# A change to a kernel

A Trainium2 kernel in raw Bass. Each change is traced through the code before it is run; then its result is given, and at the end why.

## The inputs

From the reference program:

~~~python
kernel_name = 'mk_flamingo_gated_d2_seqx_r2_f53e9f'
~~~

The reference program's inputs, by name, type and shape:

~~~text
x: float32 [8, 512, 512]
ctx_1024: float32 [8, 120, 512]
mask_BxS2_ik0: int32 [8, 120]
g_xattn: float32 [2]
g_ffn: float32 [2]
L0_xattn_W_q: float32 [512, 512]
L0_xattn_W_k: float32 [512, 512]
L0_xattn_W_v: float32 [512, 512]
L0_xattn_W_o: float32 [512, 512]
L0_ffn_Wc: float32 [512, 32, 4]
L0_ffn_bc: float32 [32, 4]
L0_ffn_W1: float32 [32, 4, 512, 32]
L0_ffn_b1: float32 [32, 4, 32]
L0_ffn_W2: float32 [32, 4, 512, 32]
L0_ffn_b2: float32 [32, 4, 512]
L1_xattn_Wq: float32 [512, 512]
L1_xattn_bq: float32 [512]
L1_xattn_Wk: float32 [512, 512]
L1_xattn_bk: float32 [512]
L1_xattn_Wv: float32 [512, 512]
L1_xattn_bv: float32 [512]
L1_xattn_Wo: float32 [512, 512]
L1_xattn_bo: float32 [512]
L1_ffn_W_r: float32 [512, 512]
L1_ffn_W_k: float32 [512, 512]
L1_ffn_W_v: float32 [512, 512]
L1_ffn_mu_r: float32 [512]
L1_ffn_mu_k: float32 [512]
~~~

## The kernel

This version passes the check below. Parts that the changes do not touch are left out, as marked.

~~~python
from collections import namedtuple
from contextlib import ExitStack
import concourse.bass as bass
import numpy as np
from concourse import mybir
ALU = mybir.AluOpType
ACT = mybir.ActivationFunctionType
AX = mybir.AxisListType
F32 = mybir.dt.float32
F32R = mybir.dt.float32r
I32 = mybir.dt.int32
P = 128
B, T, D = 8, 512, 512
S2 = 120
H, DK = 16, 32
C = D // P
NT = T // P
HJ = P // DK
ES, EF, G = 128, 32, 32
NG = B * T // G
GB = T // G
GT = P // G
NTILE = B * NT
EJ = P // EF
EK = ES // EJ
EPS = 1e-5
SCALE = 1.0 / float(np.sqrt(np.float32(DK)))
BIG = 1e30
RG = 2
RING = 8
def f(ap):
    return ap.bitcast(F32)
# ... lines 33 to 45 stand in the diff
FFN_ROOMS = [("a1_wqh", (0, 16 * KB), "f_wh0 f_wl0"), ("a1_pr", (0, 16 * KB), "f_wh1 f_wl1"),
             ("a1_rp", (0, 32 * KB), "f_x4"), ("a1_xn", (0, 8 * KB), "f_mix"), ("a1_permb", (0, 8 * KB), "f_xn"),
             ("a1_x", (2 * X_SPAN, 8 * KB), "f_dif"), ("a1_x", (X_SPAN, 8 * KB), "f_xmkh"),
             ("a1_xth", (-32, 16 * KB + 32), "f_xt f_xmkl"), ("a1_qh", (0, 8 * KB), "f_xmrh"),
             ("a1_ql", (0, 8 * KB), "f_xmrl"), ("a1_bc", (0, 16 * KB), "f_wh2 f_wl2"),
             ("a1_woh", (0, 16 * KB), "f_kh f_kl"), ("a1_ath", (0, 8 * KB), "f_th"), ("a1_atl", (0, 8 * KB), "f_ka f_kk"),
             ("a1_pvs", (0, 4 * KB), "f_tmp"), ("e_b1", (0, 400), "f_mu f_gate f_stats f_mv f_mark f_ve f_rstd")]
HALF = B // 2
Engines = namedtuple("Engines", "sync gpsimd scalar vector tensor")
# ... lines 55 to 61 stand in the diff
Behind = namedtuple("Behind", "load act dve pe")
Front = namedtuple("Front", "cleared half_written written groups_read spare_banks banks")
Prepared = namedtuple("Prepared", "load_x load_weight load_constants high_parts low_parts tanh_gate power first_token "
                                  "mixes_low transposed mixes_high norm_first mixes_first transposes banks_back")
class Place:
    def __init__(self, nc, start, end):
        self.nc, self.here, self.end, self.at = nc, start, end, {}
    def __call__(self, name, shape, dt=F32):
        at = -(-self.here // 32) * 32
        self.here = at + 4 * int(np.prod(shape[1:]))
        assert self.here <= self.end, (name, self.here - self.end)
        self.at[name] = at
        return self.nc.alloc_sbuf_tensor_at(name, shape, dt, offset=at)
    def over(self, name, shape, other, dt=F32):
        return self.nc.alloc_sbuf_tensor_at(name, shape, dt, offset=self.at[other])
class Steps:
    def __init__(self, eng, sem, base=0):
        self.eng, self.sem, self.base, self.n = eng, sem, base, 0
# ... lines 80 to 82 left out
    def link(self, ins):
        self.count(ins)
        self.eng.wait_ge(self.sem, self.base + self.n)
# ... lines 86 to 108 left out
def keys_and_values(nc, sb, sem, bank, ctx_t, weights, biases, mask, mask_t, x, kh_d, kl_d, v_d, norms_d, following):
# ... lines 110 to 113 left out
    w_hl = [(sb(f"kv_wh{i}", [P, C, D], F32R), sb(f"kv_wl{i}", [P, C, D], F32R)) for i in range(3)]
    wh, wl = [a for a, _ in w_hl], [a for _, a in w_hl]
    raw = [sb.over(f"kv_raw{i}", [P, C, D], f"kv_wl{i}") for i in range(3)]
    ch, cl, craw = sb("kv_ch", [P, C, N], F32R), sb("kv_cl", [P, C, N], F32R), sb("kv_craw", [P, C, N])
    held, dropped = sb("kv_held", [P, N]), sb("kv_dropped", [P, N])
    fill = held
    kh, kl = sb("kv_kh", [P, NK, HALF], F32R), sb("kv_kl", [P, NK, HALF], F32R)
    vo = sb("kv_vo", [S2, NV, D + 1])
    bk, bv, bv_hl, low_row = sb("kv_bk", [P, C]), sb("kv_bv", [2, D]), sb("kv_bv_hl", [2, D], F32R), sb("kv_low_row", [2, 1])
    one, ones = sb("kv_one", [2, S2]), sb("kv_ones", [2, S2], F32R)
    mcol_i, vm = sb("kv_mcol_i", [S2, B], I32), sb("kv_vm", [S2, B])
    share, empty, mean = sb("kv_share", [P, B]), sb("kv_empty", [P, B]), sb("kv_mean", [P, C, B])
    stats, mv, mark = sb("kv_stats", [P, NT, 6]), sb("kv_mv", [P, NT, 2]), sb("kv_mark", [P, 1])
    ve, mhalf, norms = sb("kv_ve", [P, NT]), sb("kv_mhalf", [P, NT]), sb("kv_norms", [P, B, 2, NT])
    xb, mask_i = sb("kv_xb", [P, NX, NT, D]), sb("kv_mask_i", [P, N], I32)
# ... lines 129 to 145 left out
    def sync(sp):
# ... lines 147 to 153 left out
        def store_k(lay, u):
            n, m, half = 8 * lay + u, u // 2, u % 2
            rows, cols = slice(m * P, (m + 1) * P), slice(half * HALF, (half + 1) * HALF)
# ... lines 157 to 174 left out
        for n, (lay, kind, u) in enumerate(units):
# ... lines 176 to 199 left out
            if n == 23:
                for stored in norm_st[1:3]:
                    sp.wait_ge(stored, 16)
# ... lines 203 to 210 left out
    def gpsimd(pool):
        steps = Steps(pool, pchain)
        pool.memset(mhalf[:, :], -0.5)
        pool.memset(vo[:, :, D:D + 1], 1.0)
# ... lines 215 to 227 left out
    def scalar(act):
# ... lines 229 to 236 left out
        for n, (lay, kind, u) in enumerate(units):
# ... lines 238 to 242 left out
            if kind == "v" and lay:
# ... lines 244 to 246 left out
                act.activation(vo[:, k, D:D + 1], vm[:, u:u + 1], ACT.Copy)
                act.activation(vo[:, k, 0:D], bank[n % NB][0:S2, :], ACT.Copy, scale=vm[:, u:u + 1]).then_inc(v_done, 1)
            else:
                act.wait_ge(full[n % NB], n // NB + 1)
                if kind == "v":
# ... lines 252 to 254 left out
                    act.activation(vo[:, k, 0:D], bank[n % NB][0:S2, :], ACT.Copy).then_inc(v_done, 1)
# ... lines 256 to 268 left out
    def vector(dve):
# ... lines 270 to 274 left out
        def mask_tables():
# ... lines 276 to 278 left out
            steps.link(dve.tensor_reduce(share[:, :], held[:, :].rearrange("p (b s) -> p b s", s=S2), AX.X, ALU.add))
# ... lines 280 to 286 left out
        def norm(j):
# ... lines 288 to 300 left out
            dve.tensor_scalar(ve[:, :], mv[:, :, 1], EPS, None, ALU.add).then_inc(ve_done, 1)
        low_parts(wh[SLOT[0]], wl[SLOT[0]], raw[SLOT[0]], 0)
        low_parts(ch, cl, craw, C)
        for n, (lay, kind, u) in enumerate(units):
# ... lines 305 to 311 left out
            if kind == "k":
# ... lines 313 to 315 left out
                if lay:
                    dve.scalar_tensor_tensor(out=kl[:, k, :], in0=src[:, 0:HALF], scalar=bk[:, u // 2:u // 2 + 1],
                                             in1=f(kh[:, k, :]), op0=ALU.add, op1=ALU.subtract).then_inc(k_lo, 1)
                else:
                    dve.tensor_tensor(kl[:, k, :], src[:, 0:HALF], f(kh[:, k, :]), ALU.subtract).then_inc(k_lo, 1)
            if n == BIAS:
# ... lines 322 to 325 left out
                dve.scalar_tensor_tensor(out=bv_hl[:, :], in0=f(bv_hl[:, :]), scalar=low_row[:, 0:1], in1=bv[:, :],
                                         op0=ALU.mult, op1=ALU.add).then_inc(bv_done, 1)
# ... lines 328 to 331 left out
            if n in MEANS:
                for c in MEANS[n]:
                    ins = dve.tensor_reduce(mean[:, c], craw[:, c].rearrange("p (b s) -> p b s", s=S2), AX.X, ALU.add)
                steps.link(ins)
                of = slice(MEANS[n][0], MEANS[n][-1] + 1)
                steps.link(dve.tensor_tensor(mean[:, of], mean[:, of],
                                             share[:, :].unsqueeze(1).broadcast_to([P, len(MEANS[n]), B]), ALU.mult))
            if n in FILLS:
# ... lines 340 to 345 left out
                dve.tensor_tensor(craw[:, c], craw[:, c], fill[:, :], ALU.add).then_inc(filled, 1)
# ... lines 347 to 359 left out
    def tensor(pe):
        for n, (lay, kind, u) in enumerate(units):
# ... lines 362 to 368 left out
            if kind == "k":
                m, half = u // 2, u % 2
                cols = slice(half * HALF, (half + 1) * HALF)
# ... lines 372 to 380 left out
            else:
                cols = slice(u * S2, (u + 1) * S2)
# ... lines 383 to 393 left out
class Tiles:
    def __init__(self, nc, before, rooms):
        self.nc, self.rooms, self.places = nc, rooms, {}
        self.before = {name: at for place in before for name, at in place.at.items()}
    @property
    def at(self):
        return {name: at for place in self.places.values() for name, at in place.at.items()}
# ... lines 401 to 407 left out
    def over(self, name, shape, other, dt=F32):
        return self.nc.alloc_sbuf_tensor_at(name, shape, dt, offset=self.at[other])
class Uses:
    def __init__(self, before, turn, last, after=(), first=None):
        self.before, self.turn, self.last, self.after = before, turn, last, after
        self.first = turn if first is None else first
    def n(self, i, kind, k):
# ... lines 415 to 417 left out
        at = [x for x, name in enumerate(names) if name == kind][k]
        if i is None:
            return at
        at += len(self.before)
        if known and i == 0:
            return at
        if known and i == B:
            return at + len(self.first) + len(self.turn) * (B - 2) + len(self.last)
        return i * len(self.turn) + (at + len(self.first) - len(self.turn))
def attention(nc, lay, io, early, late, sem, eight, after, front=None, turned_place=None):
    route, merge = lay == 0, lay == 1
    if route:
        S = Uses(["score"], ["score"] * 3 + ["bc"] + ["max"] * C + ["score"], ["score"] * 3 + ["bc"])
# ... lines 431 to 436 left out
        S = Uses(["score"], ["score"] * 3 + ["ln1", "bc"] + ["max"] * C + ["score"],
                 ["score"] * 3 + ["bc"])
# ... lines 439 to 449 left out
    shapes = dict(
        wqh=([P, C, D], F32R), wql=([P, C, D], F32R), woh=([P, C, D], F32R), wol=([P, C, D], F32R),
        kl=([P, C, S2], F32R), mpick=([P, C, S2], F32R), kbd=([P, C, HJ * S2], F32R), vals=([S2, D + 1], F32),
# ... lines 453 to 457 left out
        xn=([P, NT, D], F32), x=([P, XS, NT, D] if route else [P, XS, X_SPAN // 4], F32), xr=([P, C, T], F32), mr=([P, 2 * T], F32), wch=([P, C, ES], F32R),
        wcl=([P, C, ES], F32R), bcol=([P, 1], F32), tie=([P, G], F32), lg=([P, T], F32), gmax=([P, GB], F32),
        perm=([P, T], F32), chosen=([P, NT, ES], F32), bq=([P, C], F32), bo=([P, D], F32), b2h=([ES, D], F32R), b2s=([ES, D], F32),
        b2l=([ES, D], F32R), rp=([ES, NT, GT, D], F32), permb=([ES, T], F32R), sums=([S2, H, DK], F32),
# ... lines 462 to 468 left out
    if route:
        allot(early, "wqh wql kl mpick kbd vals pick bc mx xr wch wcl bcol tie nstats nmv nmark nve nn mt " + small)
        allot(late, "qh ql xth xtl woh wol pr ath atl pvs rs rx lg gmax perm chosen xn x")
# ... lines 472 to 479 left out
    raw_q, raw_o = early.over(n_("raw_q"), [P, C, D], n_("wql")), late.over(n_("raw_o"), [P, C, D], n_("wol"))
    if merge:
        xs = xs[:, :, 0:NT * D].rearrange("p x (t d) -> p x t d", d=D)
    place_of = lambda j: j % XS if route else (j + 2) % XS
    if route:
# ... lines 485 to 487 left out
        raw_c = early.over(n_("raw_c"), [P, C, ES], n_("wcl"))
        sums = pick
    else:
        bq, bo, b2h, b2l, b2s, rp, permb, sums = (tile[n] for n in "bq bo b2h b2l b2s rp permb sums".split())
        b2 = early.over(n_("b2"), [ES, D], n_("b2l"))
    blank = xr[:, 0, :] if route else late.over(n_("blank"), [P, C * P], n_("bc"))[:, :]
    picks = blank[:, 0:C * S2].rearrange("p (c s) -> p c s", c=C)
    xn_0 = None if route else late.over(n_("xn_0"), [P, NT, D], n_("ql"))
# ... lines 496 to 498 left out
    x_in, x_st = sem(n_("x_in")), sem(n_("x_st"))
# ... lines 500 to 509 left out
    if route:
        xr_in, xn_st, perm_st, chosen_st = (sem(n_(s)) for s in ("xr_in", "xn_st", "perm_st", "chosen_st"))
# ... lines 512 to 522 left out
    prior = lambda i: None if first_turn(i) else i - 1
    ahead_by = lambda i, n: not isinstance(i, int) or i < B - n
    def turns(eng, turn, last=1, begin=2 if route else 1):
        for i in range(begin):
            turn(i)
        with eng.Fori(begin, B - last) as i:
# ... lines 529 to 534 left out
    def load_x(sp, j, sem_=x_in):
# ... lines 536 to 647 left out
    def low_parts(eng, i):
        hi, lo, raw = ((wqh, wql, raw_q), (woh, wol, raw_o))[i]
        for c in range(C):
            eng.wait_ge(w_hi[i], c + 1)
            eng.tensor_tensor(lo[:, c], raw[:, c], f(hi[:, c]), ALU.subtract).then_inc(w_lo[i], 1)
# ... lines 653 to 675 left out
    def turned(i, c):
        if i is not None:
            return f"s{c}", S.n(i, "ln1", 0)
        return FOUR[c][0], FOUR[c][1].n(None, "ln1", 0)
    def load_behind(sp, u):
# ... lines 681 to 696 left out
            sp.dma_start(bo[:, :], io["bo"].partition_broadcast(P)).then_inc(bo_in, 16)
        if u == 22:
            for k, uses in TW:
                sp.wait_ge(full[k], uses.n(None, "merge", 1) + 1)
            load_perm(sp, 1)
            for t in range(NT):
                load_experts(sp, 1, t)
        if u == 24:
            load_x(sp, 1)
# ... lines 706 to 715 stand in the diff
                load_x(sp, j, x_first[j])
        else:
            for q in range(4):
                front.written(sp, q)
            load_output_weight(sp)
            front.groups_read(sp, 3)
            sp.dma_start(b2s[:, :], io["b2"]).then_inc(b2_in, 16)
        def store_normed(i):
            sp.dma_start(tokens(io["xn_out"][i - 1]), xn[:, :, :]).then_inc(xn_st, 16)
        def store_perm(i):
            sp.wait_ge(permed, i)
            sp.dma_start(io["perm"][:, bass.ds((i - 1) * T, T)], perm[:, :]).then_inc(perm_st, 16)
# ... lines 728 to 730 left out
        def turn(i):
            last, tail = last_turn(i), route and not first_turn(i)
            ahead = not last and not (isinstance(i, int) and i == B - 2)
            if route and last:
                for k, uses in WV:
                    sp.wait_ge(full[k], uses.n(B - 2, "q", 1) + 1)
                sp.wait_ge(xn_st, 16 * (B - 2))
                sp.wait_ge(chosen_st, 16 * (B - 2))
                sp.wait_ge(x_st, 16 * (B - 3))
                after[0].load_ahead(sp, 0)
            if merge and last:
                for k, uses in WV:
                    sp.wait_ge(full[k], uses.n(B - 2, "q", 1) + 1)
                sp.wait_ge(x_st, 16 * (B - 2))
# ... lines 745 to 772 left out
            if route and ahead_by(i, XS - 1):
                if tail:
                    sp.wait_ge(x_st, 16 * i)
# ... lines 776 to 779 left out
            if merge and ahead:
                if not first_turn(i):
                    sp.wait_ge(x_st, 16 * i)
# ... lines 783 to 799 left out
            sp.dma_start(tokens(io["x_out"][i]), xs[:, place_of(i)]).then_inc(x_st, 16)
        sp.wait_ge(const, 4)
        turns(sp, turn, XS - 1 if route else 2, 2)
        if route:
# ... lines 804 to 806 left out
            sp.wait_ge(xn_st, 16 * B)
# ... lines 808 to 811 left out
            sp.wait_ge(perm_st, 16 * B)
        sp.wait_ge(x_st, 16 * B)
    def gpsimd(pool):
# ... lines 815 to 821 left out
        def add_bias(j):
            pool.wait_ge(normed, NT * (j + 1))
            for t in range(NT):
                pool.tensor_tensor(xs[:, place_of(j), t], xs[:, place_of(j), t], bo[:, :], ALU.add)\
                    .then_inc(bo_added, 1)
        def add_experts_bias(j, ts):
            if isinstance(j, int) and j == 2 and 0 in ts:
                pool.wait_ge(b2_in, 16)
            for t in ts:
                pool.wait_ge(rp_in[t], 16 * GT * (j + 1))
                for a in range(GT):
                    pool.tensor_tensor(rp[:, t, a], rp[:, t, a], b2s[:, :], ALU.add).then_inc(rp_biased, 1)
        def weigh_sums(i):
            pool.wait_ge(v_in, 16 * (i + 1))
            pool.tensor_tensor(sums[:, :, :].rearrange("s h r -> s (h r)"), pick[:, :, :].rearrange("s h r -> s (h r)"),
                               v[:, D:D + 1].broadcast_to([S2, H * DK]), ALU.mult).then_inc(sums_done, 1)
# ... lines 838 to 883 left out
    def scalar(act, step_of=None):
        def turned_high(i, cs):
            for c in cs:
                k, use = turned(i, c)
# ... lines 888 to 984 left out
                after[0].high_parts(act, 1)
                after[0].mixes_high(act, 0, 1)
                after[0].high_parts(act, 2)
        def behind(act, p):
            if p == 20:
                act.wait_ge(front.cleared, 1)
            if p == 22:
                act.wait_ge(w_in[2], 16)
# ... lines 993 to 999 stand in the diff
            if p in QUERIES_AT:
                queries(None, (QUERIES_AT.index(p),))
            if p == ROWS_AT:
                negated_max(None)
        if step_of is not None:
            return behind(act, step_of)
        turns(act, turn, 2 if route else 1)
        if route:
            every = range(4)
            after[0].evict_act(act, 0, 0, every)
            after[0].evict_act(act, 0, 1, every)
            second_norm(B, (0, 1))
            after[0].evict_act(act, 0, 2, every)
            second_norm(B, (2, 3))
            after[0].evict_act(act, 0, 3, every)
            after[0].evict_act(act, 0, 4, every)
# ... lines 1016 to 1022 stand in the diff
            steps.count(dve.memset(mark[:, t:t + 1], 0.0))
            return dve.bn_stats(stats[:, t, :], x[:, t, :])
        def variance(steps, count, ins):
            steps.link(ins)
            steps.count(dve.memset(mark[:, NT:NT + 1], 0.0))
            for t in range(NT):
                ins = dve.bn_aggr(mv[:, t, :], stats[:, t, :])
            steps.link(ins)
            if not (isinstance(count, int) and count == 0):
                dve.wait_ge(rstd_done, count)
            dve.tensor_scalar(ve[:, :], mv[:, :, 1], EPS, None, ALU.add).then_inc(ve_done, 1)
# ... lines 1034 to 1043 left out
        def later_variance(i):
# ... lines 1045 to 1053 left out
            dve.tensor_scalar(nve[:, :], nmv[:, :, 1], EPS, None, ALU.add).then_inc(nve_done, 1)
        NCHAIN = 4
        def apply(x, count, to=xn):
            if route and not (isinstance(count, int) and count == 0):
                dve.wait_ge(xn_st, 16 * count)
# ... lines 1059 to 1062 left out
        def merged(steps, i, j, t):
# ... lines 1064 to 1068 left out
            dve.scalar_tensor_tensor(out=xt, in0=bank[k][:, :], scalar=gate[:, 1:2], in1=xt,
                                     op0=ALU.mult, op1=ALU.add).then_inc(free[k], 1)
            dve.wait_ge(free[k], uses.n(i, "merge", t // 2) + 1)
            return statistics(steps, xs[:, place_of(j)], t)
        def turned_low(i, j, cs):
            for c in cs:
                k, _ = turned(i, c)
# ... lines 1076 to 1083 left out
        def queries(j, ms):
            for m in ms:
                k = WV[m % 2][0]
                dve.wait_ge(q_hi, C * j + m + 1)
                src, dst = bank[k][:, :], ql[:, m]
                if merge:
                    ins = dve.scalar_tensor_tensor(out=dst, in0=src, scalar=bq[:, m:m + 1], in1=f(qh[:, m]),
                                                   op0=ALU.add, op1=ALU.subtract)
                else:
                    ins = dve.tensor_tensor(dst, src, f(qh[:, m]), ALU.subtract)
                ins.then_inc(free[k], 1)
        def maxima(i, r, ts=range(NT)):
            for t in ts:
                k, use = max_bank(i, r, t)
                dve.wait_ge(full[k], use + 1)
                dve.tensor_reduce(mx[:, t, :, r], bank[k][:, 0:HJ * S2].rearrange("p (a s) -> p a s", a=HJ),
                                  AX.X, ALU.max).then_inc(free[k], 1)
        def begin(dve, n):
            if n == 22:
                steps = Steps(dve, dchain)
                dve.wait_ge(const, 1)
                steps.link(dve.tensor_reduce(part[:, :], ident[:, :].rearrange("p (a b) -> p b a", b=2)[:, 1, :], AX.X,
                                             ALU.add))
# ... lines 1107 to 1109 left out
            if n in MAXIMA_AFTER:
                maxima(None, *MAXIMA_AFTER[n])
# ... lines 1112 to 1115 left out
        def behind(dve, p):
            if p == 20:
                dve.wait_ge(front.cleared, 1)
            if p == 26:
                steps = Steps(dve, dchain)
                dve.wait_ge(const, 1)
                steps.link(dve.tensor_reduce(part[:, :], ident[:, :].rearrange("p (a b) -> p b a", b=2)[:, 1, :], AX.X,
                                             ALU.add))
# ... lines 1124 to 1127 left out
            if p == MERGE_AT:
                steps = Steps(dve, dchain, 2)
                for t in range(NT):
                    ins = merged(steps, None, 0, t)
                variance(steps, 0, ins)
                apply(xs[:, place_of(0)], 0, xn_0)
                low_parts(dve, 0)
            if p == NORM_AT:
                turned_low(None, 0, range(C))
# ... lines 1137 to 1143 stand in the diff
        if step_of is not None:
            return behind(dve, step_of)
        BEFORE = 2 if route else 2 + NT + 3
        def choose(steps, i):
            dve.wait_ge(full["t"], TB.n(i, "logits", 0) + 1)
            grouped = lambda a: a.rearrange("p (n t) -> p n t", t=G)
            dve.scalar_tensor_tensor(out=grouped(lg[:, :]), in0=grouped(bank["t"][:, :]),
                                     scalar=bcol[:, 0:1],
                                     in1=tie[:, :].unsqueeze(1).broadcast_to([P, GB, G]),
                                     op0=ALU.add, op1=ALU.add).then_inc(free["t"], 1)
            dve.wait_ge(free["t"], TB.n(i, "logits", 0) + 1)
            steps.link(dve.tensor_reduce(gmax[:, :], grouped(lg[:, :]), AX.X, ALU.max))
            if not (isinstance(i, int) and i == 1):
                dve.wait_ge(perm_st, 16 * (i - 1))
            dve.tensor_tensor(grouped(perm[:, :]), grouped(lg[:, :]),
                              gmax[:, :].unsqueeze(2).broadcast_to([P, GB, G]), ALU.is_equal)\
# ... lines 1160 to 1162 left out
        def turn(i):
# ... lines 1164 to 1186 left out
            else:
                dve.wait_ge(x_st, 16 * (B - 1))
# ... lines 1189 to 1194 left out
            dve.scalar_tensor_tensor(out=rx[:, :], in0=f(rx[:, :]), scalar=part[:, 0:1], in1=rs[:, :],
                                     op0=ALU.mult, op1=ALU.add).then_inc(free["m"], 1)
# ... lines 1197 to 1208 left out
            if not last:
                queries(j, (1, 2))
                maxima(i, 0)
                maxima(i, 1, (0, 1))
                queries(j, (3,))
                maxima(i, 1, (2, 3))
                maxima(i, 2)
            for t in range(NT):
# ... lines 1217 to 1226 left out
                dve.scalar_tensor_tensor(out=xt, in0=bank[k][:, :], scalar=gate[:, 0:1], in1=xt,
                                         op0=ALU.mult, op1=ALU.add).then_inc(free[k], 1)
# ... lines 1229 to 1231 left out
                if t == 0 and not last:
                    maxima(i, 3)
# ... lines 1234 to 1236 left out
                after[0].mixes_first(dve, 1)
                after[0].low_parts(dve, 2)
        dve.wait_ge(const, 4)
        turns(dve, turn, 3 if route else 1)
        if route:
            steps = Steps(dve, dchain, BEFORE + FIRST + TURN * (B - 1))
            apply(xs[:, place_of(B - 1)], B - 1)
            second_norm(B, range(C))
# ... lines 1245 to 1251 stand in the diff
            for c in cs:
                k, use = turned(i, c)
                pe.wait_ge(free[k], use)
                src = xn_0 if i is None else xn
                for t in range(NT):
                    last = pe.transpose(bank[k][:, t * P:(t + 1) * P], src[:, t, c * P:(c + 1) * P],
                                        ident[:, :])
                last.then_inc(full[k], 1)
# ... lines 1260 to 1268 left out
        def first_ready(i):
            def ready(c):
                if route:
                    pe.wait_ge(xt_lo, C * (0 if i is None else i + 1) + c + 1)
                else:
                    k, use = turned(i, c)
# ... lines 1275 to 1278 left out
        def queries(i, m):
            k, uses = WV[m % 2]
            pe.wait_ge(free[k], uses.n(i, "q", m // 2))
            cols = slice(m * P, (m + 1) * P)
# ... lines 1283 to 1301 left out
        def scores(i, j, g):
# ... lines 1303 to 1309 left out
            for n, rhs in enumerate((qh[:, g], ql[:, g], qh[:, g], mt[:, :])):
                if g == 0 and n == 3:
                    pe.wait_ge(free["t"], TB.n(i, "mt", 0) + 1)
                for b in range(HJ):
                    at = slice(b * DK, (b + 1) * DK)
                    lhs = kbd[at, g, b * S2:(b + 1) * S2] if n < 2 else (kl if n == 2 else mpick)[at, g, :]
                    ins = pe.matmul(bank[f"s{b}"][0:S2, :], lhs, rhs[at], start=(n == 0), stop=(n == 3))
                    if n == 3:
                        ins.then_inc(full[f"s{b}"], 1)
        def merge_tile(i, j, t):
# ... lines 1320 to 1323 left out
            out, cols = bank[k], slice(t * P, (t + 1) * P)
# ... lines 1325 to 1336 left out
        def behind(pe, p):
            if p == 20:
                pe.wait_ge(front.cleared, 1)
            if p == MERGE_AT:
                pe.wait_ge(e_lo, 1)
                front.spare_banks(pe)
                for t in range(NT):
                    merge_tile(None, 0, t)
            if p == NORM_AT:
                first_norm(None, range(C))
            if p in QUERIES_AT:
                m = QUERIES_AT.index(p)
                if m == 0:
# ... lines 1350 to 1359 stand in the diff
            if p == 2 * EK - 1:
                pe.wait_ge(const, 4)
                front.banks(pe)
                scores(None, 0, 0)
        def begin(pe, n):
            if n == 23:
                pe.wait_ge(w_lo[0], C)
            if n in MAXIMA_AFTER:
                if n == 24:
                    pe.wait_ge(kbd_in, 16 * HJ)
                r, ts = MAXIMA_AFTER[n]
                for t in ts:
# ... lines 1372 to 1385 left out
        def choices(i):
            pe.wait_ge(permed, i)
            pe.wait_ge(free["t"], TB.n(i, "chosen", 0))
            for t in range(NT):
                last = pe.transpose(bank["t"][:, t * ES:(t + 1) * ES], perm[:, t * P:(t + 1) * P], ident[:, :])
            last.then_inc(full["t"], 1)
        def turn(i):
# ... lines 1393 to 1415 left out
            def spread():
# ... lines 1417 to 1419 left out
                for g in range(C):
                    for q in range(C):
                        at = slice(q * DK, (q + 1) * DK)
                        ins = pe.matmul(bank[f"s{q}"][:, g * TQ:(g + 1) * TQ], bc[at, g, :], rx[at, :], start=True,
# ... lines 1424 to 1473 left out
            for t in range(NT):
                k, uses = WV[t % 2]
                pe.wait_ge(free[k], uses.n(i, "o", t // 2))
                out, cols = bank[k][:, :], slice(t * P, (t + 1) * P)
# ... lines 1478 to 1492 left out
        if route:
# ... lines 1494 to 1497 left out
            after[0].gather(pe, 0, 0)
            after[0].gather(pe, 0, 1)
            second_norm(B, (0, 1))
            after[0].gather(pe, 0, 2)
            second_norm(B, (2, 3))
            after[0].gather(pe, 0, 3)
            logits(B)
            after[0].gather(pe, 0, 4)
            choices(B)
            after[0].gather(pe, 0, 5)
            after[0].gather(pe, 0, 6)
            pe.wait_ge(free["t"], TB.n(B, "chosen", 0) + 1)
            after[0].gather(pe, 0, 7)
# ... lines 1511 to 1517 left out
    ahead = Ahead(load_weights, load_first, load_first_keys, load_second, load_output_weight, constants, first_norm, query_weights_high, query_weights_low,
                  first_norm_high, first_norm_low,
                  lambda act, n: scalar(act, n), lambda dve, n: vector(dve, n), lambda pe, n: tensor(pe, None, n))
    return Engines(sync, gpsimd, scalar, vector, tensor), ahead
def experts(nc, sb, sem, eight, io, behind):
    XQ = NTILE // 4
    WG, WE = EK // 4, 4 * EJ
    SETS, TS = NTILE // 4, 4
# ... lines 1526 to 1541 stand in the diff
    x_in = [[sem(f"e_x_in{i}{q}") for q in range(4)] for i in range(2)]
    chosen_in, w1_in, b1_in = [sem(f"e_chosen_in{q}") for q in range(4)], [sem(f"e_w1_in{w}") for w in range(RW)], \
        sem("e_b1_in")
    relued = sem("e_relued")
    cleared = sem("e_cleared")
    w2_in, out_st = [sem(f"e_w2_in{g}") for g in range(4)], [sem(f"e_out_st{i}") for i in range(RO)]
    def use(n, a):
        u = 4 * n + a
        return u % RB, u // RB
    def uses(b, n):
        return len(range(b, 4 * n, RB))
    def on_act(s, a):
        return a < 2 or (a == 2 and s % 2 == 0)
    def slot(u):
        return ring[u % RO // 2][:, u % 2]
    def expert(k, a):
# ... lines 1558 to 1564 stand in the diff
    def load_tokens(sp, c, q):
        sp.dma_start(xc[c % 2][:, q * XQ:(q + 1) * XQ], io["xn"][q * XQ:(q + 1) * XQ].rearrange(
            "n p d -> p n d")[:, :, c * P:(c + 1) * P]).then_inc(x_in[c % 2][q], 16)
    def load_choices(sp, q):
        tiles = slice(q * XQ, (q + 1) * XQ - (NT if q == 3 else 0))
        sp.dma_start(chosen[:, tiles], io["chosen"][:, tiles]).then_inc(chosen_in[q], 16)
    def load_w1(sp, r):
        c, w = r // WG, r % WG
        sp.dma_start(w1[:, r % RW], io["w1"][c * P:(c + 1) * P, w * WE * EF:(w + 1) * WE * EF].rearrange(
            "p (e f) -> p e f", f=EF)).then_inc(w1_in[r % RW], 16)
    def load_w2(sp, g, q):
        n = KS // 4
        ks = slice(q * n, (q + 1) * n)
        sp.dma_start(w2[g][:, ks], io["w2"].rearrange("(g k p) d -> g p k d", p=P, k=KS)[g][:, ks]).then_inc(w2_in[g], 16)
    def load_ahead(sp, part):
        if part == 0:
# ... lines 1581 to 1584 left out
            for r in range(RW):
# ... lines 1586 to 1591 left out
                load_tokens(sp, 1, q)
    def sync(sp):
        for c in range(C):
            for s in range(SETS):
                for a in range(4):
                    b, n = use(SETS * c + s, a)
                    sp.wait_ge(g_full[b], n + 1)
                if s % 2 and c + 2 < C:
                    load_tokens(sp, c + 2, s // 2)
# ... lines 1601 to 1609 stand in the diff
        for u in range(EK):
            for p in (2 * u, 2 * u + 1):
                for q in range(2):
                    b, n = result_bank(p, q)
                    sp.wait_ge(g_free[b], n + 1)
            sp.dma_start(io["rp"][2 * u // EK][u % (EK // 2)], slot(u)).then_inc(out_st[u % RO], 16)
            behind[0].load(sp, u)
    def half_written(sp):
        for q in range(RO):
            sp.wait_ge(out_st[q], 16 * (EK // 2 // RO))
    def written(eng, q):
# ... lines 1621 to 1635 stand in the diff
            dst, src = gathered(c, s, a)
            dve.tensor_copy(dst, src).then_inc(g_free[b], 1)
    def scalar(act):
        def results(p):
            u = p // 2
            if p % 2 == 0 and u >= RO:
                act.wait_ge(out_st[u % RO], 16 * (u // RO))
            for q in range(2):
                if result_on_act(p, q):
                    b, n = result_bank(p, q)
                    act.wait_ge(g_full[b], n + 1)
                    act.activation(slot(u)[:, 2 * (p % 2) + q], gbank[b][:, :], ACT.Copy).then_inc(g_free[b], 1)
            behind[0].act(act, p)
        for c in range(1, C):
            for s in range(SETS):
                evict_act(act, c, s, [a for a in range(4) if on_act(s, a)])
        for w in range(WG):
            part = inner[:, 4 * w:4 * w + 4, :]
            act.wait_ge(h_free[w % 2], (WG * (C - 1) + w) // 2 + 1)
# ... lines 1655 to 1658 left out
        for p in range(2 * (WG - EARLY), 2 * EK):
            results(p)
    def vector(dve):
        def results(p):
# ... lines 1663 to 1665 left out
            for q in range(2):
                if not result_on_act(p, q):
                    b, n = result_bank(p, q)
                    dve.wait_ge(g_full[b], n + 1)
                    dve.tensor_copy(slot(u)[:, 2 * (p % 2) + q], gbank[b][:, :]).then_inc(g_free[b], 1)
            behind[0].dve(dve, p)
        def add(c, w):
            part = inner[:, 4 * w:4 * w + 4, :]
            dve.wait_ge(h_full[w % 2], (WG * c + w) // 2 + 1)
            src = hbank[w % 2][:, :].rearrange("p (k n) -> p k n", n=NG)
            if c == 0:
                before = b1[:, 4 * w:4 * w + 4].unsqueeze(2).broadcast_to([P, 4, NG])
                if w == 0:
                    dve.wait_ge(b1_in, 16)
            else:
                before = part
# ... lines 1682 to 1690 stand in the diff
        for p in range(2 * (WG - EARLY), 2 * EK):
            results(p)
    def gather(pe, c, s):
        if c == 0 and s % 2 == 0:
            pe.wait_ge(chosen_in[s // 2], 16)
        if s % 2 == 0:
            pe.wait_ge(x_in[c % 2][s // 2], 16 * (c // 2 + 1))
        for a in range(4):
            b, n = use(SETS * c + s, a)
            pe.wait_ge(g_free[b], n)
        for t in range(TS):
            for a in range(4):
                rows = slice(a * G, (a + 1) * G)
                b, _ = use(SETS * c + s, a)
                ins = pe.matmul(gbank[b][:, t * ES:(t + 1) * ES], xc[c % 2][rows, TS * s + t, :],
                                chosen[rows, TS * s + t, :], start=True, stop=True)
                if t == TS - 1:
                    ins.then_inc(g_full[b], 1)
    def tensor(pe):
        def hidden(c, w):
            if w == 0:
                for b in range(RB):
                    pe.wait_ge(g_free[b], uses(b, SETS * (c + 1)))
            r = WG * c + w
            pe.wait_ge(w1_in[r % RW], 16 * (r // RW + 1))
# ... lines 1716 to 1724 stand in the diff
            k, h = p % EK, p // EK
            if k % 4 == 0:
                pe.wait_ge(relued, k // 4 + 1)
            if k % KS == 0:
                pe.wait_ge(w2_in[k // KS], 16 * 4)
            for q in range(2):
                b, n = result_bank(p, q)
                pe.wait_ge(g_free[b], n)
            for a in range(EJ):
                rows, (q, c) = slice(a * EF, (a + 1) * EF), divmod(a, 2)
                b, _ = result_bank(p, q)
                ins = pe.matmul(gbank[b][c * NH:(c + 1) * NH, :], inner[rows, k, h * NH:(h + 1) * NH],
                                w2[k // KS][rows, k % KS, :], start=True, stop=True, skip_group_check=True)
                if c:
# ... lines 1739 to 1748 stand in the diff
        for p in range(2 * (WG - EARLY), 2 * EK):
            results(p)
    def clear(pool, numbers):
        b, n = use(2 * SETS, 0)
        pool.wait_ge(g_full[b], n + 1)
        pool.sem_clear(numbers)
        pool.drain().then_inc(cleared, 1)
        pool.wait_ge(relued, WG)
    def groups_read(pool, number):
        b, n = result_bank(EK + number * KS - 1, 1)
        pool.wait_ge(g_full[b], n + 1)
    def spare_banks(pe):
        for b in (4, 5):
            pe.wait_ge(g_free[b], uses(b, SETS * C))
        for w in range(2):
            pe.wait_ge(h_free[w], WG * C // 2)
    def banks(pe):
        for q in range(2):
            for p in (2 * EK - 2, 2 * EK - 1):
                b, n = result_bank(p, q)
                pe.wait_ge(g_free[b], n + 1)
    return Engines(sync, gpsimd=clear, scalar=scalar, vector=vector, tensor=tensor), \
        Begun(load_ahead, gather, evict_act, evict_dve, on_act, chosen), \
        Front(cleared, half_written, written, groups_read, spare_banks, banks)
def feed_forward(nc, tile, sem, eight, ident, mhalf, io):
    BANK = dict(f_k0=0, f_k1=1, f_v0=2, f_v1=3, f_t0=6, f_t1=5, f_r0=7, f_r1=4)
    TURN_BANK = ("f_t0", "f_t1", "f_v0", "f_v1")
    def turned(i, c):
        if i is None:
            return TURN_BANK[c % 2], c // 2
        return TURN_BANK[c], i + 2 if c < 2 else 3 * i + 1
# ... lines 1780 to 1782 left out
    wh, wl = ([tile(f"f_{n}{i}", [P, C, D], F32R) for i in range(3)] for n in ("wh", "wl"))
    raws = [tile.over(f"f_raw{i}", [P, C, D], f"f_wl{i}") for i in range(3)]
    mu, gate = tile("f_mu", [P, 2, C]), tile("f_gate", [P, 1])
    x4 = tile("f_x4", [P, 4, NT, D])
    xn = tile("f_xn", [P, NT, D])
# ... lines 1788 to 1795 left out
    th, tmp = tile("f_th", [P, NT, D]), tile("f_tmp", [P, 2, D])
    bank = {k: eight[i] for k, i in BANK.items()}
    full, free = {k: sem(k + "_full") for k in BANK}, {k: sem(k + "_free") for k in BANK}
    w_in, c_in, x_in, x_st = [sem(f"f_w_in{i}") for i in range(3)], sem("f_c_in"), sem("f_x_in"), sem("f_x_st")
# ... lines 1800 to 1802 left out
    stored = sem("f_stored")
# ... lines 1804 to 1818 left out
    def low_parts(eng, i):
        for c in range(C):
            eng.wait_ge(w_hi[i], c + 1)
            eng.tensor_tensor(wl[i][:, c], raws[i][:, c], f(wh[i][:, c]), ALU.subtract).then_inc(w_lo[i], 1)
# ... lines 1823 to 1839 left out
    def transposed(act, i, chunks=range(C)):
        for c in chunks:
            k, use = turned(i, c)
# ... lines 1843 to 1848 left out
    def norm(dve, steps, x, j):
# ... lines 1850 to 1857 left out
        dve.tensor_scalar(ve[:, :], mv[:, :, 1], EPS, None, ALU.add).then_inc(ve_done, 1)
# ... lines 1859 to 1862 left out
    def mixes(dve, steps, i, j, a):
        for c in range(C):
            if a == 0:
                k, use = turned(i, c)
# ... lines 1867 to 1870 left out
            dve.scalar_tensor_tensor(out=mix[:, a, c % 2], in0=dif[:, c], scalar=mu[:, a, c:c + 1],
                                     in1=xt[:, c, 0:T], op0=ALU.mult, op1=ALU.add).then_inc(mixed[a], 1)
# ... lines 1873 to 1880 left out
    def transposes(pe, i, chunks=range(C)):
        pe.wait_ge(xn_done, NT * (1 if i is None else i + 2))
        for c in chunks:
            k, use = turned(i, c)
# ... lines 1885 to 1891 left out
    def sync(sp):
        def turn(i):
            if not isinstance(i, int):
                sp.wait_ge(x_st, 16 * i)
                sp.sem_inc(stored, 1)
# ... lines 1897 to 1899 left out
            sp.dma_start(io["out"][i].rearrange("(t p) d -> p t d", p=P), x4[:, i % 4]).then_inc(x_st, 16)
# ... lines 1901 to 1904 left out
        sp.wait_ge(x_st, 16 * B)
# ... lines 1906 to 1950 left out
    def vector(dve):
# ... lines 1952 to 1955 left out
        def turn(i):
# ... lines 1957 to 1969 left out
            for t in range(NT):
                dve.wait_ge(free[f"f_r{t % 2}"], 2 * i + t // 2 + 1)
                dve.wait_ge(full[f"f_v{t % 2}"], out_use(i, t) + 1)
                dve.scalar_tensor_tensor(out=tmp[:, t % 2], in0=th[:, t], scalar=1.0, in1=bank[f"f_v{t % 2}"][:, :],
                                         op0=ALU.add, op1=ALU.mult).then_inc(free[f"f_v{t % 2}"], 1)
                dve.wait_ge(free[f"f_v{t % 2}"], out_use(i, t) + 1)
                xt_ = x4[:, i % 4, t]
                dve.scalar_tensor_tensor(out=xt_, in0=tmp[:, t % 2], scalar=gate[:, 0:1], in1=xt_,
                                         op0=ALU.mult, op1=ALU.add).then_inc(out_done, 1)
# ... lines 1979 to 1982 left out
    def tensor(pe, banks_read):
        pe.wait_ge(w_lo[0], C)
        def turn(i):
            pe.wait_ge(mix_lo[0], C * (i + 1))
            for m in range(C):
                cols = slice(m * P, (m + 1) * P)
# ... lines 1989 to 1996 left out
            for t in range(NT):
                cols = slice(t * P, (t + 1) * P)
# ... lines 1999 to 2003 left out
            for t in range(NT):
                cols = slice(t * P, (t + 1) * P)
# ... lines 2006 to 2014 left out
def build(nc, a, out):
# ... lines 2016 to 2018 left out
    kh_d = [dram(f"s_kh{i}", (D, N)) for i in range(2)]
    kl_d = [dram(f"s_kl{i}", (D, N)) for i in range(2)]
    v_d = [dram(f"s_v{i}", (N, D + 1)) for i in range(2)]
    x1_d, x3_d, xn_d = dram("s_x1", (B, T, D)), dram("s_x3", (B, T, D)), dram("s_xn", (B, T, D))
    norms_d = dram("s_norms", (B, P, 2, NT))
    perm_d = dram("s_perm", (ES, B * T))
    chosen_d = dram("s_chosen", (P, NTILE, ES))
    rp_d = [dram(f"s_rp{i}", (EK // 2, P, EJ, D)) for i in range(2)]
# ... lines 2027 to 2033 left out
    with ExitStack() as ctx:
# ... lines 2035 to 2037 left out
        WQ = 4 * 2 * C * D
        spaces = dict(late=Place(nc, split, top), weights=Place(nc, base, split), tables=Place(nc, base + 32 + WQ, split))
        behind, later = [], []
        ex, begun, front = experts(nc, spaces, sem, eight, dict(
            chosen=chosen_d, xn=xn_d.rearrange("b (t p) d -> (b t) p d", p=P), w1=a["w1"], b1=a["b1"], w2=a["w2"],
            rp=rp_d), behind)
        mine = len(sem.held)
        l0, ahead = attention(nc, 0, first, Place(nc, base, split), Place(nc, split, top), sem, eight, [begun],
                              turned_place=Place(nc, top - 4 * KB - 32, top))
# ... lines 2047 to 2094 left out
def kernel(**inputs):
# ... lines 2096 to 2099 left out
    by_use = lambda a: a.reshape(EK // 2, 2, 2, 2, *a.shape[2:]).transpose(0, 2, 3, 1, *range(4, a.ndim + 2))\
        .reshape(ES, *a.shape[2:])
    arrays = dict(
        x=g["x"], x_t=g["x"].transpose(0, 2, 1), ctx_t=g["ctx_1024"].reshape(B * S2, D).T, mask=g["mask_BxS2_ik0"], mask_t=g["mask_BxS2_ik0"].T,
        g_xattn=g["g_xattn"], g_ffn=g["g_ffn"],
        q0=g["L0_xattn_W_q"].T, k0=g["L0_xattn_W_k"].T, v0=g["L0_xattn_W_v"].T, o0=g["L0_xattn_W_o"].T,
        wc=g["L0_ffn_Wc"].reshape(D, ES), bc=g["L0_ffn_bc"].reshape(ES),
        w1=by_use(g["L0_ffn_W1"]).transpose(1, 0, 2).reshape(D, ES * EF),
        b1=by_use(g["L0_ffn_b1"]).reshape(EK, P).T,
        w2=by_use(g["L0_ffn_W2"]).transpose(0, 2, 1).reshape(ES * EF, D),
        b2=g["L0_ffn_b2"].reshape(ES, D),
# ... lines 2111 to 2121 left out
    out = nc.dram_tensor("out", (B, T, D), F32, kind="ExternalOutput").ap()
    build(nc, aps, out)
    return run_bass_kernel_spmd(nc, [feed], core_ids=[0]).results[0]["out"]
~~~

## The check

Each version is built for the chip and then run in the instruction-level simulator with its race detector on. The run must end, and the outputs must be finite and agree with the reference within bounds. A version can fail by a data race, a semaphore race, a deadlock, NaN or inf, wrong values, a read of memory that it has not written, or a refusal by the build. The simulator fills memory that was never written with NaN and refuses most reads of bytes that still belong to an earlier tile.

## Change 1, to the kernel above

~~~diff
--- before.py
+++ after.py
@@ -33,13 +33,14 @@
 EARLY_BYTES = 56800
 KB = 1024
 X_SPAN = 24 * KB + 32
+ROWS = 64 * KB - 64
 SECOND_ROOMS = [("e_chosen", (0, 16 * KB), "a1_woh a1_wol"), ("e_xc1", (0, 16 * KB), "a1_xn a1_ath"),
                 ("e_inner", (0, 16 * KB), "a1_pr"),
                 ("e_inner", (16 * KB, 7600), "a1_mx a1_ident a1_kl a1_mpick a1_rs a1_rx"),
-                ("e_gt0", (0, 3 * X_SPAN), "a1_x"), ("e_gt0", (8 * KB, 8 * KB), "a1_bc a1_b2s"),
-                ("e_gt0", (16 * KB, 8 * KB + 32), "a1_vals a1_pick a1_mt a1_sums"),
-                ("e_gt0", (32 * KB + 32, 16 * KB), "a1_pvs a1_atl"), ("e_gt0", (56 * KB + 64, 8 * KB), "a1_ql"),
-                ("e_gt0", (64 * KB + 64, 64 * KB - 96),
+                ("e_gt", (ROWS, 3 * X_SPAN), "a1_x"), ("e_gt", (ROWS + 8 * KB, 8 * KB), "a1_bc a1_b2s"),
+                ("e_gt", (ROWS + 16 * KB, 8 * KB + 32), "a1_vals a1_pick a1_mt a1_sums"),
+                ("e_gt", (ROWS + 32 * KB + 32, 16 * KB), "a1_pvs a1_atl"), ("e_gt", (ROWS + 56 * KB + 64, 8 * KB), "a1_ql"),
+                ("e_gt", (0, ROWS),
                  "a1_rp a1_wqh a1_wql a1_permb a1_b2h a1_b2l a1_bo a1_kbd a1_mhalf a1_gate a1_part a1_stats a1_mv a1_mark "
                  "a1_ve a1_rstd a1_bq"),
                 ("e_xc0", (0, 16 * KB), "a1_xth a1_xtl"), ("e_w1", (0, 8 * KB), "a1_qh")]
@@ -55,7 +56,8 @@
 LN_STEPS = 4
 QUERIES_AFTER = {23: (0, 1), 24: (2,), 26: (3,)}
 MAXIMA_AFTER = {n: ((n - 24) // 2, (0, 1) if n % 2 == 0 else (2, 3)) for n in range(24, 32)}
-MERGE_AT, NORM_AT, QUERIES_AT, MAXIMA_AT, ROWS_AT = 39, 40, (42, 44, 47, 51), (45, 49, 53, 55), 57
+MERGE_AT, WEIGHT_AT, NORM_AT, QUERIES_AT, ROWS_AT = 41, 43, 45, (47, 49, 51, 53), 58
+MAXIMA_AT = {49 + n: (n // 2, (0, 1) if n % 2 == 0 else (2, 3)) for n in range(8)}
 Ahead = namedtuple("Ahead", "load_weights load_first load_keys load_second load_output_weight constants first_norm query_weights_high query_weights_low first_norm_high "
                             "first_norm_low begin_act begin_dve begin_pe")
 Begun = namedtuple("Begun", "load_ahead gather evict_act evict_dve on_act chosen")
@@ -706,10 +708,6 @@
         if u == 28:
             load_v(sp, 0)
     HALF_U = EK // 2
-    def stored(eng):
-        eng.wait_ge(xn_st, 16 * B)
-        eng.wait_ge(x_st, 16 * B)
-        eng.wait_ge(perm_st, 16 * B)
     def sync(sp):
         if route:
             for j in range(3):
@@ -993,7 +991,7 @@
                 act.activation(b2h[:, :], b2[:, :], ACT.Copy).then_inc(e_hi, 1)
                 act.wait_ge(c_in, 16 * 3)
                 act.activation(gate[:, :], gate[:, :], ACT.Tanh).then_inc(gated, 1)
-            if p == MERGE_AT:
+            if p == WEIGHT_AT:
                 query_weights_high(act)
             if p == NORM_AT:
                 turned_high(None, range(C))
@@ -1016,7 +1014,6 @@
             choices_out(B)
             for s in range(5, B):
                 after[0].evict_act(act, 0, s, [a for a in every if after[0].on_act(s, a)])
-            stored(act)
     def vector(dve, step_of=None):
         steps = Steps(dve, dchain)
         def statistics(steps, x, t):
@@ -1137,7 +1134,7 @@
             if p in QUERIES_AT:
                 queries(0, (QUERIES_AT.index(p),))
             if p in MAXIMA_AT:
-                maxima(None, MAXIMA_AT.index(p))
+                maxima(None, *MAXIMA_AT[p])
             if p == 2 * EK - 1:
                 dve.wait_ge(bo_in, 16)
                 dve.tensor_scalar(bo[:, :], bo[:, :], gate[:, 0:1], None, ALU.mult).then_inc(bo_gated, 1)
@@ -1245,7 +1242,6 @@
             choose(steps, B)
             for s in range(5, B):
                 after[0].evict_dve(dve, 0, s, [a for a in range(4) if not after[0].on_act(s, a)])
-            stored(dve)
     def tensor(pe, banks_read=None, step_of=None):
         def first_norm(i, cs):
             pe.wait_ge(normed, NT * (1 if i is None else i + 2))
@@ -1350,10 +1346,10 @@
                     pe.wait_ge(w_lo[0], C)
                 queries(None, m)
             if p in MAXIMA_AT:
-                r = MAXIMA_AT.index(p)
-                if r == 0:
+                r, ts = MAXIMA_AT[p]
+                if p == min(MAXIMA_AT):
                     pe.wait_ge(kbd_in, 16 * HJ)
-                for t in range(NT):
+                for t in ts:
                     max_tile(None, 0, r, t)
             if p == ROWS_AT:
                 max_rows(None)
@@ -1526,16 +1522,18 @@
     RB, RO, KS, RW = 6, 4, 8, 4
     NH = NG // 2
     EARLY = 2
-    gt = [sb["late"](f"e_gt{i}", [P, ES, NG]) for i in range(2)]
+    EW, GS = ES // WG, NG // SETS
+    gt = sb["late"]("e_gt", [P, WG, WG, EW, GS])
+    w2_rest = sb["late"]("e_w2", [P, 4 * KS * D + 8])
     xc = [sb["late"]("e_xc0", [P, NTILE, P]), sb["tables"]("e_xc1", [P, NTILE, P])]
     w1, b1 = sb["late"]("e_w1", [P, RW, WE, EF]), sb["late"]("e_b1", [P, EK])
     inner = sb["tables"]("e_inner", [P, EK, NG])
     chosen = sb["weights"]("e_chosen", [P, NTILE, ES])
-    flat = gt[0][:, :, :].rearrange("p e n -> p (e n)")
     ring = [x[:, :, :].rearrange("p n d -> p (n d)").rearrange("p (q e d) -> p q e d", e=EJ, d=D) for x in (chosen, xc[1])]
     by_step = lambda a: a.rearrange("p (k d) -> p k d", d=D)
+    turned = lambda c: c % 2 == 1
     w2 = [by_step(xc[0][:, :, :].rearrange("p n d -> p (n d)"))] + \
-        [by_step(flat[:, 4 * KB * g:4 * KB * (g + 1)]) for g in range(3)]
+        [by_step(w2_rest[:, g * KS * D:(g + 1) * KS * D]) for g in range(3)]
     gbank, hbank = [eight[i] for i in (0, 1, 2, 3, 4, 7)], [eight[i] for i in (5, 6)]
     g_full, g_free = [sem(f"e_g_full{i}") for i in range(RB)], [sem(f"e_g_free{i}") for i in range(RB)]
     h_full, h_free = [sem(f"e_h_full{i}") for i in range(2)], [sem(f"e_h_free{i}") for i in range(2)]
@@ -1558,7 +1556,7 @@
         q, c = divmod(a, 2)
         return 8 * (k // 2) + 4 * c + 2 * (k % 2) + q
     def result_on_act(p, q):
-        return q == 0 or (p >= EK and p % 2 == 1)
+        return q == 0 or (p >= EK and (p % 2 == 1 or MERGE_AT < p <= NORM_AT))
     def result_bank(p, q):
         b = 2 * (p % 2) + q
         return b, uses(b, SETS * C) + p // 2
@@ -1601,9 +1599,10 @@
                 if c:
                     sp.wait_ge(h_full[s % 2], (SETS * (c - 1) + s) // 2 + 1)
                     load_w1(sp, WG * (c - 1) + s + RW)
-                if c == C - 1:
-                    for q in (0, 1):
-                        load_w2(sp, s // 2, 2 * (s % 2) + q)
+                if (c == 1 and s >= 4) or c == 2:
+                    load_w2(sp, c + s // 4 - (c == 1), s % 4)
+                if c == C - 1 and s < 4:
+                    load_w2(sp, 0, s)
         for s in range(WG - RW):
             sp.wait_ge(h_full[s % 2], (SETS * (C - 1) + s) // 2 + 1)
             load_w1(sp, WG * (C - 1) + s + RW)
@@ -1621,15 +1620,21 @@
         eng.wait_ge(out_st[q], 16 * (EK // RO))
     def gathered(c, s, a):
         b, _ = use(SETS * c + s, a)
-        at = GB * s + TS * a
-        return gt[c % 2][:, :, at:at + TS], gbank[b][:, :].rearrange("p (t e) -> p e t", t=TS)
+        ts = slice(TS * a, TS * (a + 1))
+        dst = gt[:, :, s, :, ts] if turned(c) else gt[:, s, :, :, ts]
+        return dst, gbank[b][:, :].rearrange("p (t w e) -> p w e t", t=TS, w=WG)
+    def block_read(eng, c, s):
+        if c:
+            eng.wait_ge(h_full[s % 2], (WG * (c - 1) + s) // 2 + 1)
     def evict_act(act, c, s, banks):
+        block_read(act, c, s)
         for a in banks:
             b, n = use(SETS * c + s, a)
             act.wait_ge(g_full[b], n + 1)
             dst, src = gathered(c, s, a)
             act.activation(dst, src, ACT.Copy).then_inc(g_free[b], 1)
     def evict_dve(dve, c, s, banks):
+        block_read(dve, c, s)
         for a in banks:
             b, n = use(SETS * c + s, a)
             dve.wait_ge(g_full[b], n + 1)
@@ -1682,9 +1687,9 @@
             dve.tensor_tensor(part, src, before, ALU.add).then_inc(h_free[w % 2], 1)
         for c in range(1, C + 1):
             for s in range(SETS):
+                add(c - 1, s)
                 if c < C:
                     evict_dve(dve, c, s, [a for a in range(4) if not on_act(s, a)])
-                add(c - 1, s)
                 if c == C and s >= EARLY:
                     results(2 * (s - EARLY))
                     results(2 * (s - EARLY) + 1)
@@ -1716,9 +1721,10 @@
             pe.wait_ge(h_free[w % 2], (WG * c + w) // 2)
             for b in range(4):
                 for a in range(EJ):
-                    e = expert(4 * w + b, a)
-                    ins = pe.matmul(hbank[w % 2][a * EF:(a + 1) * EF, b * NG:(b + 1) * NG],
-                                    w1[:, r % RW, b * EJ + a, :], gt[c % 2][:, e, :], start=True, stop=True,
+                    e = expert(4 * w + b, a) - EW * w
+                    rhs = gt[:, w, :, e, :] if turned(c) else gt[:, :, w, e, :]
+                    out = hbank[w % 2][a * EF:(a + 1) * EF, b * NG:(b + 1) * NG].rearrange("p (s g) -> p s g", g=GS)
+                    ins = pe.matmul(out, w1[:, r % RW, b * EJ + a, :], rhs, start=True, stop=True,
                                     skip_group_check=True)
             ins.then_inc(h_full[w % 2], 1)
         def results(p):
@@ -1739,10 +1745,12 @@
                     ins.then_inc(g_full[b], 1)
             behind[0].pe(pe, p)
         for c in range(1, C + 1):
+            if c < C:
+                gather(pe, c, 0)
             for s in range(SETS):
-                if c < C:
+                hidden(c - 1, s)
+                if c < C and s:
                     gather(pe, c, s)
-                hidden(c - 1, s)
                 if c == C and s >= EARLY:
                     results(2 * (s - EARLY))
                     results(2 * (s - EARLY) + 1)
~~~

### Trace

1. The diff, hunk by hunk.
- Rooms: `e_gt0` becomes `e_gt` with offset `ROWS = 64 * KB - 64`. The `a1_rp...` list moves to (0, ROWS).
- Step constants: new `MERGE_AT`, `WEIGHT_AT`, `NORM_AT`, `QUERIES_AT` and `ROWS_AT`. `MAXIMA_AT` becomes a dict.
- `stored` and its two calls (ACT, DVE) go.
- `query_weights_high` moves to 43. Maxima come in half groups on DVE and PE.
- Experts: one `gt` [P,8,8,16,16], a new `w2_rest`, and new `w2` views. `result_on_act` is widened.
- SP: the `load_w2` schedule changes.
- Evictions: new `gathered`, and `block_read` waits on `h_full`.
- DVE issues `add` before `evict_dve`. `hidden` gets a new rhs and out. PE issues `hidden` before `gather` for s > 0.

2. Shapes. EK=32, WG=8, NG=128, SETS=8, EW=16, GS=16. `gt` is 8·8·16·16·4 = 65536 bytes. `w2_rest` is 4·(16384+8) = 65568 bytes. The old pair took 131072, so growth is 32 bytes. The last `e_b1` use in the late space ends near 152K+32+400 = 156080 bytes. The line that sets `top` is left out, so the total cannot be formed.

3. Does the new index carry the same data? `gathered` writes bank column t·128+16w+e' to (s,w,e',4a+t) for even c and to (w,s,e',4a+t) for odd c, and the old column was 16s+4a+t. `hidden` reads s,g as 16s+g. `expert(4w+b,a) - 16w` = 8(b//2)+4c+2(b%2)+q, from 0 to 15. The out view `(s g)` has 8·16 = 128 columns in one bank. Source and destination both have shape [P,8,16,4]. The reads are VectorE/ScalarE from PSUM to SBUF, and PE reads SBUF, all legal. The values agree.

4. Is overwriting the single `gt` safe? For c=0 `hidden(0,w)` reads `gt[:, :, w, e, :]`, and evict(1,s) writes `gt[:, :, s, :, ts]`, the set that w=s read. For c=2, evict writes `gt[:, s]`, which `hidden(1,s)` read as `gt[:, w, :, e, :]`. `block_read` waits `h_full[s % 2]` at (8(c-1)+s)//2+1: (1,0) gives 1, (2,3) gives h_full[1] ≥ 6, (3,7) gives h_full[1] ≥ 12. `hidden` number 8(c-1)+s is increment number (…)//2+1 on its parity, exact. The increment sits on the last matmul, and the Trainium skill's TensorE page says matmuls complete in program order. Closed.

5. Are those reads preceded by all writes? `hidden(c,0)` waits for every `g_free[b]` at `uses(b, SETS*(c+1))`, so all evictions of c from both engines are in, before the first read. Later w follow on the same queue.

6. Can the new waits lock? PE: gather(1,0), hidden(0,0), hidden(0,1), gather(1,1). gather(1,0) is set 8, u=32..35, needing u=26..29, from c=0. hidden(0,0) needs only c=0 evictions. evict(1,0) then passes. gather(1,1), u=36..39, needs u=30..33, the last two from set 8, whose evictions need hidden(0,0), already issued. DVE does add(0,0), evict(1,0), add(0,1), so `h_free` for hidden(0,2) needs add(0,0) only. At the end, gather(3,7) follows hidden(2,7), and hidden(3,0) waits for evict(3,7), which needs hidden(2,7). No cycle.

7. SP schedule. c=1, s=4..7 loads g=1; c=2 loads g=2 for s<4 and g=3 after; c=3, s<4 loads g=0, with q 0..3 each. Each `w2_in[g]` reaches 64, which is the `16 * 4` waited. g=0 lies on xc[0], read by gather c=2, and SP has waited for every `g_full` of c=2. g=1..3 lie in `w2_rest`, 64K to 112K, never touched by `gt`.

8. Do the removed `stored` waits expose layer 0's stores? They protected the source tiles of `xn_st`, `x_st` and `perm_st`. ACT and DVE now write c=1 into the first 64K only, the same bytes as old gt[0], which c=0 evictions wrote before `stored` in the passing code. The upper 64K is first written by SP's `load_w2` at c=1, and SP's own queue holds `sp.wait_ge(xn_st, 16 * B)`, `perm_st` and `x_st` before it. ACT and DVE have left layer 0 by then, since gather(1,4)'s `g_full` needs their c=1 frees.

9. Does `pool.sem_clear` still follow every use? It waits for gather(2,0), u=64, b=4, count 11. That gather needs x_in[0][0] ≥ 32, loaded by SP after its store waits. It also needs frees of u=58..61, which include both ACT (58, 60, 61) and DVE (59). Ordered.

10. Layer 1 rooms. x slot 0 is 64K-64..72K-64, in w2[1] plus 64 bytes of `gt`. bc/b2s are in w2[1]. vals begins at 80K-64 (w2[1] and w2[2]). x slot 1 is 88K-32..96K-32, in w2[2]. pvs/atl are 96K-32..112K-32 (w2[2], w2[3]). x slot 2 is 112K..120K and ql 120K..128K, in the unused tail. No tile reaches a later w2 group than it did before. `load_x(sp, 1)` at u=24 follows p=49, while w2[1] ends at p=47; `load_v` at u=28 follows p=57, w2[2] ends at 55. xc0 starts at 128K+32, so the `-32` room starts at 128K, just past ql. The first room's tiles overlay `gt`, whose last reader is `hidden(3,7)`, as with old gt[1]. Their load steps are partly left out and unchanged.

11. DVE at p=41 runs `low_parts(dve, 0)`, which waits `w_hi[0]`, now written by ACT at 43. Is that a cycle? ACT reaches 43 only through results 42 and 43. PE's 42 needs p=40 freed; DVE's q=1 share of 40 precedes its step 41. PE's 43 needs 41, odd, all ACT. Result 42, q=1, would have been DVE's, but `MERGE_AT < p <= NORM_AT` gives it to ACT. ACT therefore reaches 43 and DVE is released. 44 is ACT's too. DVE resumes results at 46. Of DVE's step 41, the merge tiles need only its `merged` frees, ahead of `low_parts`.

12. Bank order for queries and maxima. Old order: q0 q1 m0 q2 m1 q3 m2 m3. New: q0@47, q1@49, m0@49-50, q2@51, m1@51-52, q3@53, m2@53-54, m3@55-56. It is identical, so use counts hold. PE and DVE both place queries before maxima within a step. Row maxima at 58 follow 56, and `mt` lies over w2[2], read last at 55.

13. SP at u=22 waits for `merge` of step 41 and runs after p=45, so it does not block on later work. PE waits for `kbd_in` once, at 49, the first key.

14. No fault is found. The riskiest access is the c+1 eviction into the only `gt`, closed by `eng.wait_ge(h_full[s % 2], ...)`; next comes the DVE/ACT coupling at 41 to 43, closed by the widened `result_on_act`. Left open: the unseen `top` and some unseen load steps. The forecast is a pass.

Verdict before the run: it passes the check (chance of passing: 84 in 100).

### Result

The version passed the check. It also gave the right result on a Trainium2 chip.

## Why change 1 passed

A near version failed with a data race:

~~~text
RaceCondition: Single-core race (core 0)
WRITE(a1_ql_156) without proper synchronization with prior op WRITE(f_xt_208) which is Pool instruction #343, but this WRITE is only synchronized with Pool instructions through #333.
Prior Instruction I-2040 :  PL Memset out=[dt.float32@f_xt_208_set:[[2052, 128], [513, 4]]] mode=Const constant=0 
[cut]
~~~

From that version to this one:

~~~diff
--- before.py
+++ after.py
@@ -1525,5 +1525,5 @@
     EW, GS = ES // WG, NG // SETS
     gt = sb["late"]("e_gt", [P, WG, WG, EW, GS])
-    w2_rest = sb["late"]("e_w2", [P, 4, KS * D])
+    w2_rest = sb["late"]("e_w2", [P, 4 * KS * D + 8])
     xc = [sb["late"]("e_xc0", [P, NTILE, P]), sb["tables"]("e_xc1", [P, NTILE, P])]
     w1, b1 = sb["late"]("e_w1", [P, RW, WE, EF]), sb["late"]("e_b1", [P, EK])
@@ -1534,5 +1534,5 @@
     turned = lambda c: c % 2 == 1
     w2 = [by_step(xc[0][:, :, :].rearrange("p n d -> p (n d)"))] + \
-        [by_step(w2_rest[:, g, :]) for g in range(3)]
+        [by_step(w2_rest[:, g * KS * D:(g + 1) * KS * D]) for g in range(3)]
     gbank, hbank = [eight[i] for i in (0, 1, 2, 3, 4, 7)], [eight[i] for i in (5, 6)]
     g_full, g_free = [sem(f"e_g_full{i}") for i in range(RB)], [sem(f"e_g_free{i}") for i in range(RB)]
~~~

The tightest spot is the seam between `a1_ql` and `f_xt`. Counted from the start of `e_gt`, `a1_ql` has room at `ROWS + 56 * KB + 64` = 120K, 8K long, so it ends at 128K. The next stage's `f_xt` is placed by `("a1_xth", (-32, 16 * KB + 32), "f_xt f_xmkl")`, 32 bytes before `a1_xth`, and `a1_xth` starts where `e_xc0` starts.

`w2_rest` as `[P, 4 * KS * D + 8]` takes 65568 bytes. `e_xc0` then starts at 128K + 32 and `f_xt` at 128K, exactly past `a1_ql`.

The near version had `[P, 4, KS * D]`, 65536 bytes. There `e_xc0` starts at 128K and the room of `f_xt` at 128K - 32, inside the last 32 bytes of `a1_ql`. The message names this pair: a write of `a1_ql` not ordered with the Pool memset of `f_xt`, whose pattern writes one column in each of four chunks of 513. Likely that is column 0, the first word of the room. The memset is the earlier of the two, and by the message the write of `a1_ql` is synchronized with Pool only through instruction #333, not with #343.

The deciding rule, that unordered writes must not share bytes, comes from the message; the offsets come from the code. The reused `gt` is held separately by `eng.wait_ge(h_full[s % 2], ...)`.

The trace in hindsight. The forecast was right. Step 10 decided the exposed place: "the `-32` room starts at 128K, just past ql", which recounts correctly and is what the near version broke. Steps 4 to 6 close the reuse of `gt`, and step 11 the ACT and DVE coupling.

Step 14 ranked the `gt` eviction as riskiest and did not mention the zero-byte seam. Step 2 could not form the total because `top` is left out, and step 10 rested partly on left-out load steps. The build and the passing run settle the space and, for the simulator, those loads; the chip run gave the right result.

To carry over. When a buffer that anchors later overlays is resized or split, recompute in bytes every room placed relative to its neighbours, negative offsets included, and check that tiles of stages not ordered with each other stay disjoint.
